# A change to a kernel

A Trainium2 kernel in raw Bass. Each change is traced through the code before it is run; then its result is given, and at the end why.

## The inputs

The reference program's inputs, by name, type and shape:

~~~text
L0_attn_x: float32 [16, 256, 128]
L0_attn_W_qkv: float32 [3072, 128]
L0_attn_b_qkv: float32 [3072]
L0_attn_W_o: float32 [128, 1024]
L0_attn_b_o: float32 [128]
L0_ffn_w_gate: int32 [384, 128]
L0_ffn_w_up: int32 [384, 128]
L0_ffn_w_down: int32 [128, 384]
L1_attn_W_qkv: float32 [128, 384]
L1_attn_b_qkv: float32 [384]
L1_attn_W_out: float32 [128, 128]
L1_attn_b_out: float32 [128]
L1_ffn_w_gate: int32 [384, 128]
L1_ffn_w_up: int32 [384, 128]
L1_ffn_w_down: int32 [128, 384]
L2_attn_Wq: float32 [128, 128]
L2_attn_Wk: float32 [128, 128]
L2_attn_Wv: float32 [128, 128]
L2_ffn_router_w: float32 [128, 4]
L2_ffn_router_b: float32 [4]
L2_ffn_wq: float32 [4, 128, 128]
L2_ffn_bq: float32 [4, 128]
L2_ffn_wk: float32 [4, 128, 128]
L2_ffn_bk: float32 [4, 128]
L2_ffn_wv: float32 [4, 128, 128]
L2_ffn_bv: float32 [4, 128]
L2_ffn_wo: float32 [4, 128, 128]
L2_ffn_bo: float32 [4, 128]
L3_attn_qkv_w: float32 [128, 384]
L3_attn_qkv_b: float32 [384]
L3_attn_out_w: float32 [128, 128]
L3_attn_out_b: float32 [128]
L3_ffn_k0: bool [256, 512]
L3_ffn_k1: bool [512, 512]
L3_ffn_k2: bool [512, 128]
L3_ffn_s0: float32 []
L3_ffn_s1: float32 []
L3_ffn_s2: float32 []
~~~

## The kernel

This version passes the check below. Parts that the changes do not touch are left out, as marked.

~~~python
from contextlib import ExitStack
import numpy as np
import concourse.bass as bass
from concourse import mybir
F32 = mybir.dt.float32
BF16 = mybir.dt.bfloat16
I32 = mybir.dt.int32
U8 = mybir.dt.uint8
ALU = mybir.AluOpType
ACT = mybir.ActivationFunctionType
AX_X = mybir.AxisListType.X
P = 128
D = 128
BATCHES = 16
SEQ = 256
# ... lines 16 to 18 left out
HEADS = 16
HD = 8
SLOT = 32
PAIRS = HEADS // 2
GROUP_ROWS = 64
MASK_ROW = 48
MAX_ROW = 49
ZERO_ROW = 51
LEAD = 4
EXPERTS = 4
# ... lines 29 to 32 left out
FREQS = D // 2 + 1
# ... lines 34 to 37 left out
class Plan:
    def __init__(self, jobs, weights, unroll, first, rounds, drain, misc_uses=()):
        self.jobs, self.weights, self.unroll, self.first = jobs, weights, unroll, first
        self.rounds, self.drain, self.misc_uses = rounds, drain, misc_uses
# ... lines 42 to 45 left out
        self.wq, self.wk, self.wv, self.wo, self.bq, self.bk, self.bqk, self.bv, self.bo = wq, wk, wv, wo, bq, bk, bqk, bv, bo
        self.bo_parts, self.wq2, self.wk2, self.rot_bias, self.tables = bo_parts, wq2, wk2, rot_bias, tables
        self.router, self.router_b, self.exp_scale, self.ones_value = router, router_b, exp_scale, ones_value
# ... lines 49 to 53 left out
def stage(nc, ctx, name):
    held = []
    def sem(n):
        held.append(ctx.enter_context(nc.semaphore(f"{name}_{n}")))
        return held[-1]
    def sb(n, shape, dt=F32):
        return ctx.enter_context(nc.sbuf_tensor(f"{name}_{n}", shape, dt))
# ... lines 61 to 76 left out
def batch_stats(dve, m, b):
    for t in range(2):
        last = dve.bn_stats(m.stats2[:, b, t, :], m.x32[:, b, t, :])
    return last
def group_stats(dve, m, g):
    for k in range(4):
        last = dve.bn_stats(m.stats4[:, g, k, :], m.x4[:, g, k, :])
# ... lines 84 to 86 left out
        sem, sb, begin = stage(nc, ctx, name)
# ... lines 88 to 92 left out
        mean, dif, var, root, rstd, tmp, guarded, shift = (small[:, k, :] for k in range(8))
        stats_done, dve_step, guarded_ready, root_ready = sem("stats_done"), sem("dve_step"), sem("guarded_ready"), sem("root_ready")
# ... lines 95 to 167 left out
        self.plan, self.at = plan, at
        self.turns = turns
        self.past = turns * plan.unroll if turns is not None else 0
    def has(self, off):
        return 0 <= self.at + off < self.plan.jobs
    def known(self, off, least=0):
        return self.at + off >= least
    def n(self, off, per=1, plus=0):
        return self.past * per + ((self.at + off) * per + plus)
    def parity(self, off):
        return (self.at + off) % 2
    def quarter(self, off):
        return (self.at + off) % 4
    def expert(self, off):
        return (self.at + off) % self.plan.weights
    def batch(self, off):
        b = (self.at + off) // self.plan.weights
        return b if self.turns is None else self.turns * (self.plan.unroll // self.plan.weights) + b
# ... lines 186 to 189 left out
        step = self.at + off - uses[mine][1]
# ... lines 191 to 194 left out
def wait_alone(engine, sem, value, passed):
    engine.wait_ge(sem, value)
    engine.sem_inc(passed, 1)
def pipeline(engine, plan, step):
    for at in range(-LEAD, plan.first):
        step(Step(plan, at, None))
    with engine.Fori(0, plan.rounds) as turns:
        for u in range(plan.unroll):
            step(Step(plan, plan.first + u, turns))
    for at in range(plan.first + plan.rounds * plan.unroll, plan.jobs + plan.drain):
# ... lines 205 to 212 stand in the diff
        projections = 2 if rotary else 1
        raw = sb("raw", [P, projections, 2, SEQ])
        turned = sb("turned", [P, 2, SEQ]) if rotary else None
        rest = sb("rest", [P, 2, SEQ])
        parts = sb("parts", [P, 2, 3, SEQ], BF16)
# ... lines 218 to 226 stand in the diff
        yT = sb("yT", [P, SEQ])
        psS = [ctx.enter_context(nc.psum_tensor(f"{name}_psS{k}", [P, 512], F32)) for k in range(2)]
        psT = [ctx.enter_context(nc.psum_tensor(f"{name}_psT{k}", [P, 512], F32)) for k in range(2)]
        psO = [ctx.enter_context(nc.psum_tensor(f"{name}_psO{k}", [P, 512], F32)) for k in range(2)]
        shared = [ctx.enter_context(nc.psum_tensor(f"{name}_shared{k}", [P, 512], F32)) for k in range(2)]
        scratch = nc.dram_tensor(f"{name}_scratch", (2, 2, 3, P, SEQ), BF16, kind="Internal").ap()
        stats_done = sem("stats_done")
        ones_set, mask_cleared, tokens_ready = sem("ones_set"), sem("mask_cleared"), sem("tokens_ready")
        sp_passed, pool_passed = sem("sp_passed"), sem("pool_passed")
        misc_full = [sem("misc_full0"), sem("misc_full1")]
        misc_taken = [sem("misc_taken0"), sem("misc_taken1")]
        turned_ready, raw_ready, high_ready = sem("turned_ready"), sem("raw_ready"), sem("high_ready")
        rest_ready, middle_ready = sem("rest_ready"), sem("middle_ready")
# ... lines 240 to 251 stand in the diff
        def wait_taken_alone(engine, s, kind, off, passed):
            bank, count = s.use(kind, off)
            wait_alone(engine, misc_taken[bank], count, passed)
        def wait_full(engine, s, kind, off):
            bank, count = s.use(kind, off)
            engine.wait_ge(misc_full[bank], count)
            return shared[bank], misc_taken[bank]
        block = begin()
        @block.sync
        def _(sp):
# ... lines 262 to 304 stand in the diff
            pe.wait_ge(ones_set, 1)
            if clear_mask:
                pe.wait_ge(mask_cleared, 32)
            def fill(s, kind, off):
                bank, count = s.use(kind, off)
                if s.turns is not None or count > 1:
                    pe.wait_ge(misc_taken[bank], count - 1)
                return shared[bank], misc_full[bank]
            def project_qk(s, kind, wq, wk):
                pe.wait_ge(tokens_ready, s.n(3, 1, 1))
                ps, full = fill(s, kind, 3)
                xc = xcur[:, s.quarter(3), :]
# ... lines 317 to 395 stand in the diff
                    mm = pe.matmul(ps[:, t * D:(t + 1) * D], yT[:, t * P:(t + 1) * P], w.wo[:, e, :], start=False, stop=True)
                mm.then_inc(full, 1)
# ... lines 398 to 423 stand in the diff
            def copy_qk(s, kind, which):
                ps, taken = wait_full(act, s, kind, 3)
                if which == 0 and s.known(3, 1):
                    if rotary:
# ... lines 428 to 430 left out
                e = s.expert(3)
                for k in range(2):
                    bias = w.rot_bias[:, 2 * which + k:2 * which + k + 1] if rotary else (w.bq, w.bk)[k][:, e:e + 1]
# ... lines 434 to 476 stand in the diff
            for i in range(2):
                last = dve.memset(values[:, :, :, 8 * i:8 * i + 8, 9 * i + HD:9 * i + HD + 1], w.ones_value)
# ... lines 479 to 518 stand in the diff
                                                     scalar=m.gate[:, b, t, e:e + 1], in1=m.x32[:, b, t, :],
                                                     op0=ALU.mult, op1=ALU.add)
                else:
# ... lines 522 to 541 stand in the diff
            def tokens(s):
                if s.known(4, 4):
                    wait_taken_alone(pool, s, "v", 0, pool_passed)
                pool.tensor_copy(xcur[:, s.quarter(4), :], m.xT16[:, s.batch(4), :]).then_inc(tokens_ready, 1)
# ... lines 546 to 554 left out
            def split(s):
# ... lines 556 to 561 left out
                if s.known(3, 1):
                    wait_alone(pool, parts_saved, s.n(3, 16), pool_passed)
                pool.tensor_copy(parts[:, :, 0, :], whole).then_inc(high_ready, 1)
                wait_alone(pool, high_ready, s.n(3, 1, 1), pool_passed)
                pool.tensor_tensor(rest[:, :, :], whole, parts[:, :, 0, :], ALU.subtract).then_inc(rest_ready, 1)
                wait_alone(pool, rest_ready, s.n(3, 1, 1), pool_passed)
# ... lines 568 to 593 stand in the diff
    plan = Plan(jobs=jobs, weights=L0_PAIRS, unroll=L0_PAIRS, first=L0_PAIRS + 2,
                           rounds=BATCHES - 2, drain=2)
    with ExitStack() as ctx:
# ... lines 597 to 603 stand in the diff
        negmax = sb("negmax", [P, 2, 4])
        sums = sb("sums", [P, 2, 4])
        rsum = sb("rsum", [P, 2, 4])
        zT = sb("zT", [P, 2, SEQ])
# ... lines 608 to 614 stand in the diff
        pv_ready, zT_ready, out_done, x_updated = sem("pv_ready"), sem("zT_ready"), sem("out_done"), sem("x_updated")
        out_step, pool_passed, stats_done = sem("out_step"), sem("pool_passed"), sem("stats_done")
        block = begin()
        @block.sync
        def _(sp):
            for dst, src in m.later_loads:
# ... lines 621 to 627 stand in the diff
                        wait_alone(pool, v_projected, s.n(2), pool_passed)
                    pool.tensor_copy(xcur[:, :], m.xT16[:, s.batch(2), :]).then_inc(tokens_ready, 1)
                if s.has(-1):
                    wait_alone(pool, rsum_ready, s.n(-1, 1, 1), pool_passed)
                    if s.known(-1, 2):
                        wait_alone(pool, pv_ready, s.n(-1, 1, -1), pool_passed)
                    pool.tensor_tensor(vr[:, s.parity(-1), :, :], v[:, s.parity(-1), :, :],
                                       rsum[:, s.parity(-1), :].unsqueeze(2).to_broadcast([P, 4, L0_HD]), ALU.mult).then_inc(vr_ready, 1)
# ... lines 636 to 655 stand in the diff
                    pe.wait_ge(tokens_ready, s.batch(1) + 1)
                if s.known(1, 1):
                    pe.wait_ge(q_ready, s.n(1))
                    pe.wait_ge(k_ready, s.n(1))
                pe.matmul(psQ[:, 0:SEQ], w.wq[:, p * P:(p + 1) * P], xcur[:, :], start=True, stop=True)
                pe.matmul(psQ[:, SEQ:512], w.wk[:, p * P:(p + 1) * P], xcur[:, :], start=True, stop=True).then_inc(qk_projected, 1)
                if s.known(1, 1):
                    pe.wait_ge(v_ready, s.n(1))
                for t in range(2):
                    mm = pe.matmul(psV[:, t * P:(t + 1) * P], xcur[:, t * P:(t + 1) * P], w.wv[:, p * P:(p + 1) * P], start=True, stop=True)
                mm.then_inc(v_projected, 1)
            def prob_values(s):
                b = s.parity(-1)
                pe.wait_ge(vr_ready, s.n(-1, 1, 1))
                if s.known(-1, 1):
                    pe.wait_ge(zT_ready, s.n(-1))
                for h in range(2):
                    pe.matmul(psZ[64 * h:64 * h + 64, P:SEQ], vr[:, b, 2 * h + 1, :], probs[:, b, h, SEQ:384], start=True, stop=False,
                              tile_position=(0, 64 * h), skip_group_check=True)
                for h in range(2):
                    mm = pe.matmul(psZ[64 * h:64 * h + 64, 0:SEQ], vr[:, b, 2 * h, :], probs[:, b, h, 0:SEQ], start=False, stop=True,
                                   tile_position=(0, 64 * h), skip_group_check=True)
                mm.then_inc(pv_ready, 1)
            def project_out(s):
# ... lines 680 to 683 left out
                for t in range(2):
                    mm = pe.matmul(psX[:, t * D:(t + 1) * D], zT[:, b, t * P:(t + 1) * P], w.wo[:, p, :],
                                   start=(p == 0 and t == 0), stop=False, skip_group_check=True)
                mm.then_inc(out_step, 1)
                if p == L0_PAIRS - 1:
                    for t in range(2):
                        mm = pe.matmul(psX[:, t * D:(t + 1) * D], m.ones[:, :], w.bo[:, :], start=False, stop=True, skip_group_check=True)
# ... lines 691 to 701 stand in the diff
                    prob_values(s)
# ... lines 703 to 716 stand in the diff
                        act.wait_ge(negmax_ready, s.n(0, 2, h + 1))
                        if h == 0 and s.known(0, 2):
                            act.wait_ge(pv_ready, s.n(0, 1, -1))
                        act.activation(probs[:, a, h, 0:SEQ], psS[a][h][:, 0:SEQ], ACT.Exp, bias=negmax[:, a, 2 * h:2 * h + 1],
# ... lines 721 to 723 left out
                if s.has(-1):
                    act.wait_ge(pv_ready, s.n(-1, 1, 1))
                    if s.known(-1, 2):
                        act.wait_ge(out_step, s.n(-1, 1, -1))
                    act.activation(zT[:, s.parity(-1), :], psZ[:, 0:SEQ], ACT.Copy).then_inc(zT_ready, 1)
# ... lines 729 to 735 stand in the diff
                    a = s.parity(0)
                    for h in range(2):
                        dve.wait_ge(scores_ready, s.n(0, 2, h + 1))
                        if s.known(0, 2):
                            dve.wait_ge(exp_done, s.n(0, 2, h - 3))
# ... lines 741 to 752 left out
                if s.has(-2) and s.expert(-2) == L0_PAIRS - 1:
                    b = s.batch(-2)
                    dve.wait_ge(out_done, b + 1)
                    dve.tensor_tensor(m.x16[:, b, :], psX[:, 0:SEQ], m.x16[:, b, :], ALU.add).then_inc(x_updated, 1)
                    dve.wait_ge(x_updated, b + 1)
# ... lines 758 to 768 stand in the diff
                dve.tensor_tensor(v[:, c, :, :].rearrange("p (h t) d -> p t h d", h=2),
                                  psV[:, 0:SEQ].rearrange("p (t h d) -> p t h d", t=2, h=2),
                                  w.bv[:, p * P:(p + 1) * P].rearrange("p (h d) -> p h d", h=2).unsqueeze(1).to_broadcast([P, 2, 2, L0_HD]),
                                  ALU.add).then_inc(v_ready, 1)
            pipeline(dve, plan, step)
def swiglu(nc, m, name, w):
    with ExitStack() as ctx:
        sem, sb, begin = stage(nc, ctx, name)
        silu = sb("silu", [P, 2, 512])
        hidden = sb("hidden", [P, 2, HCH, 512])
        pb = lambda n: ctx.enter_context(nc.psum_tensor(f"{name}_{n}", [P, 512], F32))
# ... lines 780 to 782 left out
        stats_done = sem("stats_done")
        block = begin()
        plan = Plan(jobs=GROUPS, weights=1, unroll=2, first=2, rounds=(GROUPS - 3) // 2, drain=1)
# ... lines 786 to 810 left out
            def step(s):
                if s.has(0):
                    for c in range(HCH):
                        act.wait_ge(projected, s.n(0, HCH, c + 1))
                        if s.known(0, 1) or c >= 2:
                            act.wait_ge(hidden_ready, s.n(0, HCH, c - 1))
                        b = bank(s, c)
                        act.activation(silu[:, b, :], gate[b][:, :], ACT.Silu).then_inc(silu_ready, 1)
# ... lines 819 to 837 left out
def sign_mlp(nc, m, w):
    CH = FF3 // P
    with ExitStack() as ctx:
        sem, sb, begin = stage(nc, ctx, "mlp")
        h0 = sb("h0", [P, 2, CH, 512])
        h1 = sb("h1", [P, CH, 512])
        pb = lambda n: ctx.enter_context(nc.psum_tensor(f"mlp_{n}", [P, 512], F32))
# ... lines 845 to 847 left out
        plan = Plan(jobs=GROUPS, weights=1, unroll=2, first=2, rounds=(GROUPS - 4) // 2, drain=1)
# ... lines 849 to 877 left out
            def step(s):
                for c in range(CH):
                    if s.has(1):
                        act.wait_ge(p0, s.n(1, CH, c + 1))
                        if c == 0 and s.known(1, 2):
                            act.wait_ge(p1, s.n(1, CH, -CH))
                        act.activation(h0[:, s.parity(1), c, :], banks0[c % 2][:, :], ACT.Relu, scale=w.s[:, 0:1]).then_inc(h0_ready, 1)
# ... lines 885 to 887 left out
            def step(s):
                for c in range(CH):
                    if c == 2 and s.has(-1):
                        g = s.batch(-1)
                        dve.wait_ge(out_ready, s.n(-1, 1, 1))
                        dve.scalar_tensor_tensor(out=m.xg[:, g, :], in0=out[s.parity(-1)][:, :], scalar=w.s[:, 2:3], in1=m.xg[:, g, :],
                                                 op0=ALU.mult, op1=ALU.add).then_inc(x_updated, 1)
                    if s.has(0):
                        dve.wait_ge(p1, s.n(0, CH, c + 1))
                        if c == 0 and s.known(0, 1):
                            dve.wait_ge(out_ready, s.n(0))
                        dve.tensor_scalar(h1[:, c, :], banks1[c % 2][:, :], w.s[:, 1:2], 0.0, ALU.mult, ALU.max).then_inc(h1_ready, 1)
            pipeline(dve, plan, step)
def fourier_attention(nc, m, w):
    F2 = 2 * FREQS
    with ExitStack() as ctx:
        sem, sb, begin = stage(nc, ctx, "fft")
        xcur = sb("xcur", [P, 2, SEQ])
# ... lines 906 to 913 left out
        qT = sb("qT", [FREQS, 2, SEQ])
# ... lines 915 to 918 left out
        pb = lambda n: ctx.enter_context(nc.psum_tensor(f"fft_{n}", [P, 512], F32))
        psP, psQ, psC, psX = [pb("psP0"), pb("psP1")], pb("psQ"), pb("psC"), pb("psX")
        tokens_ready, projected, kqv_ready, dve_step, power_ready, size_ready = (
            sem("tokens_ready"), sem("projected"), sem("kqv_ready"), sem("dve_step"), sem("power_ready"), sem("size_ready"))
# ... lines 923 to 925 left out
        pool_passed, across_ready, stats_done = sem("pool_passed"), sem("across_ready"), sem("stats_done")
        block = begin()
        plan = Plan(jobs=BATCHES, weights=1, unroll=2, first=3, rounds=(BATCHES - 6) // 2, drain=0)
# ... lines 929 to 933 left out
            def step(s):
                if s.has(3):
                    if s.known(3, 2):
                        wait_alone(pool, projected, s.n(1, 1, 1), pool_passed)
                    pool.tensor_copy(xcur[:, s.parity(3), :], m.xT16[:, s.batch(3), :]).then_inc(tokens_ready, 1)
# ... lines 939 to 1059 left out
        sem, sb, begin = stage(nc, ctx, "router")
# ... lines 1061 to 1072 left out
        psT = ctx.enter_context(nc.psum_tensor("router_psT", [P, 512], F32))
# ... lines 1074 to 1159 left out
        rows = []
# ... lines 1161 to 1163 left out
        for row in rows:
            sp.dma_start(row, m.ones_bf[:, 0:4 * PAIRS * SEQ // P]).then_inc(rows_set, 16)
        sp.wait_ge(rows_set, 16 * len(rows))
def load(nc, m, a):
    W = Weights
    ctx = m.ctx
    sb = lambda n, s, dt=F32: ctx.enter_context(nc.sbuf_tensor(n, s, dt))
# ... lines 1171 to 1178 left out
    m.identity, m.identity_bf, m.ones = sb("identity", [P, P]), sb("identity_bf", [P, P], BF16), sb("ones", [P, P])
    m.causal, m.upto = sb("causal", [P, P], BF16), sb("upto", [P, SEQ])
# ... lines 1181 to 1184 left out
    m.mask_dram = nc.dram_tensor("mask_dram", (BATCHES, EXPERTS, SEQ), BF16, kind="Internal").ap()
    m.stackq, m.stackk = sb("stackq", [P, 4, PAIRS, SEQ], BF16), sb("stackk", [P, 4, PAIRS, SEQ], BF16)
    m.ones_bf = sb("ones_bf", [P, P], BF16)
    m.values = sb("values", [P, 2, 2, HEADS, SLOT])
    loads = []
    def held(name, shape, src, dt=F32):
        t = sb(name, shape, dt)
        full = t[tuple(slice(None) for _ in shape)]
# ... lines 1193 to 1199 left out
    rows, row_loads = [], []
# ... lines 1201 to 1204 left out
    l0_loads = len(loads)
# ... lines 1206 to 1230 left out
    m.l0_loaded, m.rest_loaded = ctx.enter_context(nc.semaphore("l0_loaded")), ctx.enter_context(nc.semaphore("rest_loaded"))
    m.l0_loads = 16 * (l0_loads + 1)
# ... lines 1233 to 1235 left out
        sem, _, begin = stage(nc, inner, "load")
# ... lines 1237 to 1267 left out
    def prepare():
        with ExitStack() as inner:
            sem, _, begin = stage(nc, inner, "prepare")
            made, folded, split_step = sem("made"), sem("folded"), sem("split_step")
            psF = inner.enter_context(nc.psum_tensor("prepare_psF", [P, 512], F32))
# ... lines 1273 to 1346 left out
    scale = np.array([np.float32(HD ** -0.5), 1.0])
# ... lines 1348 to 1403 left out
~~~

## The check

Each version is built for the chip and then run in the instruction-level simulator with its race detector on. The run must end, and the outputs must be finite and agree with the reference within bounds. A version can fail by a data race, a semaphore race, a deadlock, NaN or inf, wrong values, a read of memory that it has not written, or a refusal by the build. The simulator fills memory that was never written with NaN and refuses most reads of bytes that still belong to an earlier tile.

## Change 1, to the kernel above

~~~diff
--- before.py
+++ after.py
@@ -205,8 +205,8 @@
         step(Step(plan, at, None))
 def attention8(nc, m, name, w, weights=1, rotary=False, masked=False, clear_mask=False):
     jobs, unroll, first = BATCHES * weights, 4, 4
-    plan = Plan(jobs, weights, unroll, first, rounds=(jobs - LEAD - first) // unroll, drain=1)
-    plan.misc_uses = [("m1", 0), ("o", -1), ("v", 1), ("y", -1), ("qk", 3)] + ([("qk2", 3)] if rotary else []) + [("m0", 1), ("out", -1)]
+    plan = Plan(jobs, weights, unroll, first, rounds=(jobs - LEAD - first) // unroll, drain=2)
+    plan.misc_uses = [("qk", 3)] + ([("qk2", 3)] if rotary else []) + [("o", -2), ("m", 0), ("y", -2), ("out", -2), ("v", 0)]
     with ExitStack() as ctx:
         sem, sb, begin = stage(nc, ctx, name)
         xcur = sb("xcur", [P, 4, SEQ])
@@ -218,9 +218,9 @@
         stackq, stackk, values = m.stackq, m.stackk, m.values
         probs = sb("probs", [P, HEADS, 2 * SEQ])
         rowmax = sb("rowmax", [P, 2, HEADS, 2])
-        maxdif = sb("maxdif", [P, 2, 2, 8])
-        negmax = sb("negmax", [P, 2, 2, 2, 2, 4], BF16)
-        negmaxT = sb("negmaxT", [16, 2, SEQ], BF16)
+        maxdif = sb("maxdif", [P, 2, HEADS])
+        negmax = sb("negmax", [P, 2, 2, 2, PAIRS], BF16)
+        negmaxT = sb("negmaxT", [2 * HEADS, SEQ], BF16)
         oT = sb("oT", [P, 2, SEQ])
         rden = sb("rden", [P, 2, 2, 8])
         y = sb("y", [P, 2, D])
@@ -240,12 +240,14 @@
         parts_ready, parts_saved, stack_ready = sem("parts_ready"), sem("parts_saved"), sem("stack_ready")
         scores_ready, max_done = sem("scores_ready"), sem("max_done")
         negmax_step, negmax_ready = sem("negmax_step"), sem("negmax_ready")
-        maxrow_ready = [sem("maxrow_ready0"), sem("maxrow_ready1")]
+        maxrow_ready = sem("maxrow_ready")
         shifted_ready, exp_done = sem("shifted_ready"), sem("exp_done")
         pv_ready, oT_ready, rden_ready = sem("pv_ready"), sem("oT_ready"), sem("rden_ready")
-        stack_inc = 16 * (12 + (2 if masked else 0))
-        def group_of(u):
-            return u // 8, u // 4 % 2, u % 4
+        stack_inc = 16 * (12 + (1 if masked else 0))
+        def place(h):
+            return h // 4 % 2, 4 * (h // 8) + h % 4
+        def shifted_head(u):
+            return (-1, u + 4) if u < 12 else (0, u - 12)
         def wait_taken(engine, s, kind, off):
             bank, count = s.use(kind, off)
             engine.wait_ge(misc_taken[bank], count)
@@ -262,43 +264,48 @@
             if clear_mask:
                 for r in (0, GROUP_ROWS):
                     sp.dma_start(stackk[r + MASK_ROW:r + MASK_ROW + 1, :, :, :], stackk[r + ZERO_ROW:r + ZERO_ROW + 1, :, :, :]).then_inc(mask_cleared, 16)
-            def max_rows(s, off, half):
-                wait_taken_alone(sp, s, f"m{half}", off, sp_passed)
+            def max_rows(s):
+                wait_taken_alone(sp, s, "m", 0, sp_passed)
+                if s.known(0, 1):
+                    wait_alone(sp, shifted_ready, s.n(0, HEADS), sp_passed)
                 for g in range(2):
                     r = GROUP_ROWS * g + MAX_ROW
-                    sp.dma_start(stackq[r:r + 2, s.quarter(off), 4 * half:4 * half + 4, :],
-                                 negmaxT[8 * g:8 * g + 8, half, :]).then_inc(maxrow_ready[half], 16)
+                    sp.dma_start(stackq[r:r + 2, s.quarter(0), :, :], negmaxT[HEADS * g:HEADS * (g + 1), :]).then_inc(maxrow_ready, 16)
             def save(s):
-                wait_alone(sp, parts_ready, s.n(2, 1, 1), sp_passed)
-                if s.known(2, 1):
+                wait_alone(sp, parts_ready, s.n(3, 1, 1), sp_passed)
+                if s.known(3, 2):
                     wait_alone(sp, stack_ready, s.n(2, stack_inc), sp_passed)
-                sp.dma_start(scratch[s.parity(2)].rearrange("qk part p t -> p qk part t"),
+                sp.dma_start(scratch[s.parity(3)].rearrange("qk part p t -> p qk part t"),
                              parts[:, :, :, :]).then_inc(parts_saved, 16)
-            def stack(s):
+            def stacks(s, qk):
                 b = s.quarter(2)
-                wait_alone(sp, parts_saved, s.n(2, 16, 16), sp_passed)
-                if s.known(2, 4):
-                    wait_alone(sp, shifted_ready, s.n(-2, HEADS, HEADS), sp_passed)
+                if qk == 0:
+                    wait_alone(sp, parts_saved, s.n(2, 16, 16), sp_passed)
+                    if s.known(2, 1):
+                        wait_alone(sp, stack_ready, s.n(2, stack_inc), sp_passed)
+                    if s.known(2, 4):
+                        wait_alone(sp, shifted_ready, s.n(-2, HEADS, HEADS), sp_passed)
                 src = scratch[s.parity(2)].rearrange("qk part (g d h) t -> qk part g d h t", g=2, h=PAIRS)
                 for g in range(2):
                     for repeats, part, row in ((3, 0, 0), (2, 1, 24), (1, 2, 40)):
                         rows = slice(GROUP_ROWS * g + row, GROUP_ROWS * g + row + 8 * repeats)
-                        sp.dma_start(stackq[rows, b, :, :], src[0, part, g, :, :, :].unsqueeze(0).to_broadcast([repeats, HD, PAIRS, SEQ])).then_inc(stack_ready, 16)
-                        sp.dma_start(stackk[rows, b, :, :], src[1, 0:repeats, g, :, :, :]).then_inc(stack_ready, 16)
-                    if masked:
-                        row = m.mask_dram[s.batch(2), s.expert(2)]
-                        r = GROUP_ROWS * g + MASK_ROW
-                        sp.dma_start(stackk[r:r + 1, b, :, :],
-                                     row.unsqueeze(0).unsqueeze(0).to_broadcast([1, PAIRS, SEQ])).then_inc(stack_ready, 16)
+                        if qk == 0:
+                            sp.dma_start(stackq[rows, b, :, :], src[0, part, g, :, :, :].unsqueeze(0).to_broadcast([repeats, HD, PAIRS, SEQ])).then_inc(stack_ready, 16)
+                        else:
+                            sp.dma_start(stackk[rows, b, :, :], src[1, 0:repeats, g, :, :, :]).then_inc(stack_ready, 16)
+                if masked and qk == 1:
+                    row = m.mask_dram[s.batch(2), s.expert(2)]
+                    sp.dma_start(stackk[MASK_ROW:P:GROUP_ROWS, b, :, :],
+                                 row.unsqueeze(0).unsqueeze(0).to_broadcast([2, PAIRS, SEQ])).then_inc(stack_ready, 16)
             def step(s):
                 if s.has(2):
+                    stacks(s, 0)
+                if s.has(0):
+                    max_rows(s)
+                if s.has(2):
+                    stacks(s, 1)
+                if s.has(3):
                     save(s)
-                if s.has(0):
-                    max_rows(s, 0, 1)
-                if s.has(2):
-                    stack(s)
-                if s.has(1):
-                    max_rows(s, 1, 0)
             pipeline(sp, plan, step)
         @block.tensor
         def _(pe):
@@ -317,79 +324,81 @@
                 pe.matmul(ps[:, 0:SEQ], wq[:, s.expert(3), :], xc, start=True, stop=True)
                 pe.matmul(ps[:, SEQ:2 * SEQ], wk[:, s.expert(3), :], xc, start=True, stop=True).then_inc(full, 1)
             def project_v(s):
-                ps, full = fill(s, "v", 1)
+                ps, full = fill(s, "v", 0)
                 for t in range(2):
-                    mm = pe.matmul(ps[:, t * D:(t + 1) * D], xcur[:, s.quarter(1), t * P:(t + 1) * P],
-                                   w.wv[:, s.expert(1), :], start=True, stop=True)
+                    mm = pe.matmul(ps[:, t * D:(t + 1) * D], xcur[:, s.quarter(0), t * P:(t + 1) * P],
+                                   w.wv[:, s.expert(0), :], start=True, stop=True)
                 mm.then_inc(full, 1)
             def scores_part(s, u, t):
-                half, i, j = group_of(u)
-                r, pr, b = GROUP_ROWS * i, 4 * half + j, s.quarter(1)
+                i, pr = place(u)
+                r, b = GROUP_ROWS * i, s.quarter(1)
                 return pe.matmul(psS[u % 2][:, t * SEQ:(t + 1) * SEQ], stackq[r:r + MAX_ROW, b, pr, t * P:(t + 1) * P],
                                  stackk[r:r + MAX_ROW, b, pr, :], start=True, stop=True, tile_position=(r, 0))
             def shifted_part(s, u, t):
-                half, i, j = group_of(u)
-                r, pr, b = GROUP_ROWS * (1 - i), 4 * half + j, s.quarter(0)
+                off, h = shifted_head(u)
+                i, pr = place(h)
+                r, b = GROUP_ROWS * i, s.quarter(off)
                 return pe.matmul(psT[u % 2][:, t * SEQ:(t + 1) * SEQ], stackk[r:r + ZERO_ROW, b, pr, t * P:(t + 1) * P],
                                  stackq[r:r + ZERO_ROW, b, pr, :], start=True, stop=True, tile_position=(r, 0))
             def score_pair(s, u):
+                off, h = shifted_head(u)
                 if s.has(1):
                     if u == 0:
                         pe.wait_ge(stack_ready, s.n(1, stack_inc, stack_inc))
                     if s.known(1, 1) or u >= 2:
                         pe.wait_ge(max_done, s.n(1, HEADS, u - 1))
-                if s.has(0):
-                    if u % 8 == 0:
-                        pe.wait_ge(maxrow_ready[u // 8], s.n(0, 32, 32))
-                    if s.known(0, 1) or u >= 2:
-                        pe.wait_ge(exp_done, s.n(0, HEADS, u - 1))
+                if s.has(off):
+                    if h == 0:
+                        pe.wait_ge(maxrow_ready, s.n(0, 32, 32))
+                    if s.known(off, 1) or h >= 2:
+                        pe.wait_ge(exp_done, s.n(off, HEADS, h - 1))
                 for t in range(2):
                     if s.has(1):
                         a = scores_part(s, u, t)
                         if t == 1:
                             a.then_inc(scores_ready, 1)
-                    if s.has(0):
+                    if s.has(off):
                         b = shifted_part(s, u, t)
                         if t == 1:
                             b.then_inc(shifted_ready, 1)
-            def prob_values(s, off, k):
+            def prob_values(s, k):
                 half, i = k // 2, k % 2
                 if k == 0:
-                    wait_taken(pe, s, "v", off)
-                pe.wait_ge(exp_done, s.n(off, HEADS, 4 * k + 4))
-                if i == 0 and s.known(off, 1):
-                    pe.wait_ge(oT_ready, s.n(off, 2, half - 1))
+                    wait_taken(pe, s, "v", -1)
+                pe.wait_ge(exp_done, s.n(-1, HEADS, 4 * k + 4))
+                if i == 0 and s.known(-1, 1):
+                    pe.wait_ge(oT_ready, s.n(-1, 2, half - 1))
                 for t in range(2):
                     for j in range(4):
-                        mm = pe.matmul(psO[half][SLOT * j:SLOT * (j + 1), 0:SEQ], values[:, s.parity(off), t, 8 * i + 4 * half + j, :],
+                        mm = pe.matmul(psO[half][SLOT * j:SLOT * (j + 1), 0:SEQ], values[:, s.parity(-1), t, 8 * i + 4 * half + j, :],
                                        probs[:, 4 * k + j, t * SEQ:(t + 1) * SEQ], start=(t == 0 and i == 0), stop=(t == 1 and i == 1),
                                        tile_position=(0, SLOT * j), skip_group_check=True)
                 mm.then_inc(pv_ready, 1)
             def turn_output(s):
-                pe.wait_ge(oT_ready, s.n(-1, 2, 2))
-                ps, full = fill(s, "o", -1)
+                pe.wait_ge(oT_ready, s.n(-2, 2, 2))
+                ps, full = fill(s, "o", -2)
                 for t in range(2):
                     for half in range(2):
                         c = (2 * t + half) * P
                         mm = pe.transpose(ps[:, c:c + P], oT[:, half, t * P:(t + 1) * P], m.identity[:, :])
                 mm.then_inc(full, 1)
-            def turn_max(s, off, half):
-                pe.wait_ge(negmax_ready, s.n(off, 2, half + 1))
-                ps, full = fill(s, f"m{half}", off)
+            def turn_max(s):
+                pe.wait_ge(negmax_ready, s.n(0, 1, 1))
+                ps, full = fill(s, "m", 0)
                 for t in range(2):
-                    mm = pe.transpose(ps[0:16, 0:P].bitcast(BF16)[:, t * P:(t + 1) * P],
-                                      negmax[:, half, t, :, :, :].rearrange("p g a h -> p (g a h)"), m.identity_bf[:, :])
+                    mm = pe.transpose(ps[0:2 * HEADS, 0:P].bitcast(BF16)[:, t * P:(t + 1) * P],
+                                      negmax[:, t, :, :, :].rearrange("p g a h -> p (g a h)"), m.identity_bf[:, :])
                 mm.then_inc(full, 1)
             def turn_y(s):
-                wait_taken(pe, s, "o", -1)
-                ps, full = fill(s, "y", -1)
+                wait_taken(pe, s, "o", -2)
+                ps, full = fill(s, "y", -2)
                 for t in range(2):
                     mm = pe.transpose(ps[:, t * P:(t + 1) * P], y[:, t, :], m.identity[:, :])
                 mm.then_inc(full, 1)
             def project_out(s):
-                wait_taken(pe, s, "y", -1)
-                ps, full = fill(s, "out", -1)
-                e = s.expert(-1)
+                wait_taken(pe, s, "y", -2)
+                ps, full = fill(s, "out", -2)
+                e = s.expert(-2)
                 for t in range(2):
                     for k in range(3):
                         pe.matmul(ps[:, t * D:(t + 1) * D], m.ones_bf[:, 0:P], w.bo_parts[:, k, e, :], start=(k == 0), stop=False)
@@ -398,26 +407,22 @@
             def step(s):
                 for u in range(HEADS):
                     score_pair(s, u)
-                    if u == 2 and s.has(-1):
-                        prob_values(s, -1, 3)
-                    if u == 4 and s.has(0):
-                        turn_max(s, 0, 1)
-                    if u == 5 and s.has(-1):
-                        turn_output(s)
-                    if u in (6, 10, 14) and s.has(0):
-                        prob_values(s, 0, (u - 6) // 4)
-                    if u == 7 and s.has(1):
-                        project_v(s)
-                    if u == 8 and s.has(-1):
-                        turn_y(s)
-                    if u == 9 and s.has(3):
+                    if u == 0 and s.has(3):
                         project_qk(s, "qk", w.wq, w.wk)
                         if rotary:
                             project_qk(s, "qk2", w.wq2, w.wk2)
-                    if u == 10 and s.has(1):
-                        turn_max(s, 1, 0)
-                    if u == 12 and s.has(-1):
+                    if u == 2 and s.has(-2):
+                        turn_output(s)
+                    if u % 4 == 3 and s.has(-1):
+                        prob_values(s, u // 4)
+                    if u == 4 and s.has(0):
+                        turn_max(s)
+                    if u == 6 and s.has(-2):
+                        turn_y(s)
+                    if u == 9 and s.has(-2):
                         project_out(s)
+                    if u == 12 and s.has(0):
+                        project_v(s)
             pipeline(pe, plan, step)
         @block.scalar
         def _(act):
@@ -434,43 +439,43 @@
                     c = act.activation(raw[:, which, k, :], ps[:, k * SEQ:(k + 1) * SEQ], ACT.Identity, bias=bias)
                 c.then_inc(taken, 1)
             def exponential(s, u):
-                act.wait_ge(shifted_ready, s.n(0, HEADS, u + 1))
-                if u % 4 == 0 and s.known(0, 1):
-                    act.wait_ge(pv_ready, s.n(0, 4, u // 4 - 3))
-                act.activation(probs[:, u, :], psT[u % 2][:, :], ACT.Exp, scale=w.exp_scale).then_inc(exp_done, 1)
+                off, h = shifted_head(u)
+                if not s.has(off):
+                    return
+                act.wait_ge(shifted_ready, s.n(off, HEADS, h + 1))
+                if h % 4 == 0 and s.known(off, 1):
+                    act.wait_ge(pv_ready, s.n(off, 4, h // 4 - 3))
+                act.activation(probs[:, h, :], psT[u % 2][:, :], ACT.Exp, scale=w.exp_scale).then_inc(exp_done, 1)
             def copy_oT(s, off, half):
                 act.wait_ge(pv_ready, s.n(off, 4, 2 * half + 2))
                 if s.known(off, 1):
                     wait_taken(act, s, "o", off - 1)
                 act.activation(oT[:, half, :], psO[half][:, 0:SEQ], ACT.Copy).then_inc(oT_ready, 1)
-            def copy_max(s, off, half):
-                ps, taken = wait_full(act, s, f"m{half}", off)
-                if s.known(off, 1):
-                    act.wait_ge(maxrow_ready[half], s.n(off, 32))
-                act.activation(negmaxT[:, half, :], ps[0:16, 0:P].bitcast(BF16), ACT.Copy).then_inc(taken, 1)
+            def copy_max(s):
+                ps, taken = wait_full(act, s, "m", 0)
+                if s.known(0, 1):
+                    act.wait_ge(maxrow_ready, s.n(0, 32))
+                act.activation(negmaxT[:, :], ps[0:2 * HEADS, 0:P].bitcast(BF16), ACT.Copy).then_inc(taken, 1)
             def copy_yT(s):
-                ps, taken = wait_full(act, s, "y", -1)
-                if s.known(-1, 1):
-                    wait_taken(act, s, "out", -2)
+                ps, taken = wait_full(act, s, "y", -2)
+                if s.known(-2, 1):
+                    wait_taken(act, s, "out", -3)
                 act.activation(yT[:, :], ps[:, 0:SEQ], ACT.Copy).then_inc(taken, 1)
             def step(s):
                 for u in range(HEADS):
-                    if u == 4 and s.has(0):
-                        copy_max(s, 0, 1)
-                    if u == 8 and s.has(-1):
+                    if u == 0 and s.has(-2):
+                        copy_oT(s, -2, 1)
+                    if u == 5 and s.has(0):
+                        copy_max(s)
+                    if u == 7 and s.has(-2):
                         copy_yT(s)
-                    if u == 11 and s.has(1):
-                        copy_max(s, 1, 0)
-                    if s.has(0):
-                        exponential(s, u)
-                    if u == 2 and s.has(-1):
-                        copy_oT(s, -1, 1)
-                    if u == 9 and s.has(3):
+                    exponential(s, u)
+                    if u == 1 and s.has(3):
                         copy_qk(s, "qk", 0)
                         if rotary:
                             copy_qk(s, "qk2", 1)
-                    if u == 11 and s.has(0):
-                        copy_oT(s, 0, 0)
+                    if u == 8 and s.has(-1):
+                        copy_oT(s, -1, 0)
             pipeline(act, plan, step)
         @block.vector
         def _(dve):
@@ -479,40 +484,40 @@
             last.then_inc(ones_set, 1)
             def maxima(s, u):
                 dve.wait_ge(scores_ready, s.n(1, HEADS, u + 1))
-                if u % 8 == 0 and s.known(1, 2):
-                    dve.wait_ge(negmax_ready, s.n(1, 2, u // 8 - 3))
+                if u == 0 and s.known(1, 2):
+                    dve.wait_ge(negmax_ready, s.n(1, 1, -1))
                 dve.tensor_reduce(rowmax[:, s.parity(1), u, :], psS[u % 2][:, :].rearrange("p (t k) -> p t k", t=2),
                                   AX_X, ALU.max).then_inc(max_done, 1)
             def write_values(s):
-                ps, taken = wait_full(dve, s, "v", 1)
-                if s.known(1, 2):
-                    dve.wait_ge(pv_ready, s.n(1, 4, -4))
-                e = s.expert(1)
+                ps, taken = wait_full(dve, s, "v", 0)
+                if s.known(0, 2):
+                    dve.wait_ge(pv_ready, s.n(0, 4, -4))
+                e = s.expert(0)
                 for i in range(2):
-                    of = slice(D // 2 * (1 - i), D // 2 * (2 - i))
-                    put = dve.tensor_tensor(values[:, s.parity(1), :, 8 * i:8 * i + 8, 9 * i:9 * i + HD],
+                    of = slice(D // 2 * i, D // 2 * (i + 1))
+                    put = dve.tensor_tensor(values[:, s.parity(0), :, 8 * i:8 * i + 8, 9 * i:9 * i + HD],
                                             ps[:, 0:2 * D].rearrange("p (t c) -> p t c", t=2)[:, :, of].rearrange("p t (h d) -> p t h d", d=HD),
                                             w.bv[:, e, of].rearrange("p (h d) -> p h d", d=HD).unsqueeze(1).to_broadcast([P, 2, 8, HD]), ALU.add)
                 put.then_inc(taken, 1)
             def normalise(s):
-                ps, taken = wait_full(dve, s, "o", -1)
-                if s.known(-1, 1):
-                    wait_taken(dve, s, "y", -2)
+                ps, taken = wait_full(dve, s, "o", -2)
+                if s.known(-2, 1):
+                    wait_taken(dve, s, "y", -3)
                 o = ps[:, :].rearrange("p (t h c) -> p t h c", t=2, c=SLOT)
                 for i in range(2):
                     r = dve.reciprocal(rden[:, i, :, :], o[:, :, :, 9 * i + HD])
                 r.then_inc(rden_ready, 1)
-                dve.wait_ge(rden_ready, s.n(-1, 1, 1))
+                dve.wait_ge(rden_ready, s.n(-2, 1, 1))
                 for i in range(2):
-                    of = slice(D // 2 * (1 - i), D // 2 * (2 - i))
+                    of = slice(D // 2 * i, D // 2 * (i + 1))
                     u = dve.tensor_tensor(y[:, :, of].rearrange("p t (h d) -> p t h d", d=HD), o[:, :, :, 9 * i:9 * i + HD],
                                           rden[:, i, :, :].unsqueeze(3).to_broadcast([P, 2, 8, HD]), ALU.mult)
                 u.then_inc(taken, 1)
             def add_output(s):
-                ps, taken = wait_full(dve, s, "out", -1)
-                if s.known(-1, 1):
-                    wait_taken(dve, s, "out", -2)
-                b, e = s.batch(-1), s.expert(-1)
+                ps, taken = wait_full(dve, s, "out", -2)
+                if s.known(-2, 1):
+                    wait_taken(dve, s, "out", -3)
+                b, e = s.batch(-2), s.expert(-2)
                 if masked:
                     for t in range(2):
                         u = dve.scalar_tensor_tensor(out=m.x32[:, b, t, :], in0=ps[:, t * D:(t + 1) * D],
@@ -522,20 +527,20 @@
                     u = dve.tensor_tensor(m.x16[:, b, :], ps[:, 0:SEQ], m.x16[:, b, :], ALU.add)
                 u.then_inc(taken, 1)
             def output_stats(s):
-                wait_taken(dve, s, "out", -1)
-                batch_stats(dve, m, s.batch(-1)).then_inc(stats_done, 1)
+                wait_taken(dve, s, "out", -2)
+                batch_stats(dve, m, s.batch(-2)).then_inc(stats_done, 1)
             def step(s):
                 for u in range(HEADS):
                     if s.has(1):
                         maxima(s, u)
-                    if u == 6 and s.has(-1):
+                    if u == 3 and s.has(-2):
                         normalise(s)
-                    if u == 8 and s.has(1):
+                    if u == 10 and s.has(-2):
+                        add_output(s)
+                    if u == 11 and s.has(-2) and s.expert(-2) == weights - 1:
+                        output_stats(s)
+                    if u == 13 and s.has(0):
                         write_values(s)
-                    if u == 13 and s.has(-1):
-                        add_output(s)
-                    if u == 14 and s.has(-1) and s.expert(-1) == weights - 1:
-                        output_stats(s)
             pipeline(dve, plan, step)
         @block.gpsimd
         def _(pool):
@@ -568,26 +573,31 @@
                 pool.tensor_copy(parts[:, :, 1, :], rest[:, :, :]).then_inc(middle_ready, 1)
                 wait_alone(pool, middle_ready, s.n(3, 1, 1), pool_passed)
                 pool.tensor_tensor(parts[:, :, 2, :], rest[:, :, :], parts[:, :, 1, :], ALU.subtract).then_inc(parts_ready, 1)
-            def split_max(s, off, half):
-                wait_alone(pool, max_done, s.n(off, HEADS, 8 * half + 8), pool_passed)
-                if s.known(off, 1):
-                    wait_taken_alone(pool, s, f"m{half}", off - 1, pool_passed)
-                mx = rowmax[:, s.parity(off), 8 * half:8 * half + 8, :].rearrange("p (g h) t -> p t g h", g=2)
-                dif = maxdif[:, half, :, :].rearrange("p t (g h) -> p t g h", g=2)
-                pool.tensor_scalar(negmax[:, half, :, :, 0, :], mx, -1.0, None, ALU.mult).then_inc(negmax_step, 1)
-                wait_alone(pool, negmax_step, s.n(off, 4, 2 * half + 1), pool_passed)
-                pool.tensor_tensor(dif, mx, negmax[:, half, :, :, 0, :], ALU.add).then_inc(negmax_step, 1)
-                wait_alone(pool, negmax_step, s.n(off, 4, 2 * half + 2), pool_passed)
-                pool.tensor_scalar(negmax[:, half, :, :, 1, :], dif, -1.0, None, ALU.mult).then_inc(negmax_ready, 1)
+            def split_max(s):
+                wait_alone(pool, max_done, s.n(0, HEADS, HEADS), pool_passed)
+                if s.known(0, 1):
+                    wait_taken_alone(pool, s, "m", -1, pool_passed)
+                for i in range(2):
+                    mx = rowmax[:, s.parity(0), :, :].rearrange("p (c g j) t -> p g t c j", c=2, g=2)[:, i, :, :, :]
+                    high = negmax[:, :, i, 0, :].rearrange("p t (c j) -> p t c j", c=2)
+                    last = pool.tensor_scalar(high, mx, -1.0, None, ALU.mult)
+                last.then_inc(negmax_step, 1)
+                wait_alone(pool, negmax_step, s.n(0, 2, 1), pool_passed)
+                for i in range(2):
+                    mx = rowmax[:, s.parity(0), :, :].rearrange("p (c g j) t -> p g t c j", c=2, g=2)[:, i, :, :, :]
+                    high = negmax[:, :, i, 0, :].rearrange("p t (c j) -> p t c j", c=2)
+                    dif = maxdif[:, :, 8 * i:8 * i + 8].rearrange("p t (c j) -> p t c j", c=2)
+                    last = pool.tensor_tensor(dif, mx, high, ALU.add)
+                last.then_inc(negmax_step, 1)
+                wait_alone(pool, negmax_step, s.n(0, 2, 2), pool_passed)
+                pool.tensor_scalar(negmax[:, :, :, 1, :], maxdif[:, :, :].rearrange("p t (g h) -> p t g h", g=2), -1.0, None, ALU.mult).then_inc(negmax_ready, 1)
             def step(s):
                 if s.has(0):
-                    split_max(s, 0, 1)
+                    split_max(s)
+                if s.has(3):
+                    split(s)
                 if s.has(4):
                     tokens(s)
-                if s.has(1):
-                    split_max(s, 1, 0)
-                if s.has(3):
-                    split(s)
             pipeline(pool, plan, step)
 def attention64(nc, m, w):
     jobs = BATCHES * L0_PAIRS
@@ -597,7 +607,7 @@
         sem, sb, begin = stage(nc, ctx, "a64")
         xcur = sb("xcur", [P, SEQ])
         qT = sb("qT", [P, 2, SEQ])
-        kT = sb("kT", [P, 2, 2, SEQ])
+        kT = sb("kT", [P, 2, SEQ])
         v = sb("v", [P, 2, 4, L0_HD])
         vr = sb("vr", [P, 2, 4, L0_HD])
         probs = sb("probs", [P, 2, 2, 384])
@@ -608,7 +618,7 @@
         pb = lambda n: ctx.enter_context(nc.psum_tensor(f"a64_{n}", [P, 512], F32))
         psQ, psV, psZ, psX = pb("psQ"), pb("psV"), pb("psZ"), pb("psX")
         psS = [[pb(f"psS{a}{h}") for h in range(2)] for a in range(2)]
-        preset, tokens_ready = sem("preset"), sem("tokens_ready")
+        tokens_ready = sem("tokens_ready")
         qk_projected, q_ready, k_ready = sem("qk_projected"), sem("q_ready"), sem("k_ready")
         v_projected, v_ready, scores_ready, negmax_ready = sem("v_projected"), sem("v_ready"), sem("scores_ready"), sem("negmax_ready")
         exp_done, rsum_ready, vr_ready = sem("exp_done"), sem("rsum_ready"), sem("vr_ready")
@@ -621,7 +631,6 @@
                 sp.dma_start(dst, src).then_inc(m.rest_loaded, 16)
         @block.gpsimd
         def _(pool):
-            pool.memset(kT[:, :, :, :], 0.0).then_inc(preset, 1)
             def step(s):
                 if s.has(2) and (s.at + 2) % L0_PAIRS == 0:
                     if s.known(2, 1):
@@ -636,20 +645,25 @@
             pipeline(pool, plan, step)
         @block.tensor
         def _(pe):
-            pe.wait_ge(preset, 1)
             pe.wait_ge(m.l0_loaded, m.l0_loads)
-            def scores(s, h):
+            def scores(s):
                 a = s.parity(0)
-                if h == 0:
-                    pe.wait_ge(q_ready, s.n(0, 1, 1))
-                    pe.wait_ge(k_ready, s.n(0, 1, 1))
+                pe.wait_ge(q_ready, s.n(0, 1, 1))
+                pe.wait_ge(k_ready, s.n(0, 1, 1))
                 if s.known(0, 2):
-                    pe.wait_ge(exp_done, s.n(0, 2, h - 3))
-                ps = psS[a][h]
-                pe.matmul(ps[:, 0:P], m.identity_bf[:, :], m.causal[:, :], start=True, stop=False, skip_group_check=True)
-                pe.matmul(ps[:, 0:SEQ], kT[:, a, h, 0:P], qT[:, a, :], start=False, stop=True, skip_group_check=True)
-                pe.matmul(ps[:, SEQ:384], kT[:, a, h, P:SEQ], qT[:, a, P:SEQ], start=True, stop=False, skip_group_check=True)
-                pe.matmul(ps[:, SEQ:384], m.identity_bf[:, :], m.causal[:, :], start=False, stop=True, skip_group_check=True).then_inc(scores_ready, 1)
+                    pe.wait_ge(exp_done, s.n(0, 2, -2))
+                for h in range(2):
+                    diagonal = psS[a][h][:, :].rearrange("p (t c) -> p t c", t=2)[:, :, 0:P]
+                    pe.matmul(diagonal, m.identity_bf[:, :], m.causal[:, :].unsqueeze(1).to_broadcast([P, 2, P]),
+                              start=True, stop=False, skip_group_check=True)
+                for h in range(2):
+                    r = slice(64 * h, 64 * h + 64)
+                    pe.matmul(psS[a][h][:, 0:SEQ], kT[r, a, 0:P], qT[r, a, :], start=False, stop=False,
+                              tile_position=(64 * h, 0), skip_group_check=True)
+                for h in range(2):
+                    r = slice(64 * h, 64 * h + 64)
+                    pe.matmul(psS[a][h][:, SEQ:384], kT[r, a, P:SEQ], qT[r, a, P:SEQ], start=False, stop=True,
+                              tile_position=(64 * h, 0), skip_group_check=True).then_inc(scores_ready, 1)
             def project(s):
                 p = s.expert(1)
                 if p == 0:
@@ -691,11 +705,9 @@
                     mm.then_inc(out_done, 1)
             def step(s):
                 if s.has(0):
-                    scores(s, 0)
+                    scores(s)
                 if s.has(1):
                     project(s)
-                if s.has(0):
-                    scores(s, 1)
                 if s.has(-2):
                     project_out(s)
                 if s.has(-1):
@@ -703,14 +715,7 @@
             pipeline(pe, plan, step)
         @block.scalar
         def _(act):
-            act.wait_ge(m.l0_loaded, m.l0_loads)
-            def step(s):
-                if s.has(1):
-                    act.wait_ge(qk_projected, s.n(1, 1, 1))
-                    if s.known(1, 2):
-                        act.wait_ge(scores_ready, s.n(1, 2, -2))
-                    p = s.expert(1)
-                    act.activation(qT[:, s.parity(1), :], psQ[:, 0:SEQ], ACT.Identity, bias=w.bqk[:, p, 0:1]).then_inc(q_ready, 1)
+            def step(s):
                 if s.has(0):
                     a = s.parity(0)
                     for h in range(2):
@@ -729,7 +734,6 @@
             pipeline(act, plan, step)
         @block.vector
         def _(dve):
-            dve.wait_ge(preset, 1)
             dve.wait_ge(m.l0_loaded, m.l0_loads)
             def step(s):
                 if s.has(0):
@@ -758,11 +762,11 @@
                     batch_stats(dve, m, b).then_inc(stats_done, 1)
             def take_kv(s):
                 c, p = s.parity(1), s.expert(1)
-                dve.wait_ge(q_ready, s.n(1, 1, 1))
-                for h in range(2):
-                    r = slice(64 * h, 64 * h + 64)
-                    k = dve.tensor_scalar(kT[r, c, h, :], psQ[r, SEQ:512], w.bqk[r, p, 1:2], None, ALU.add)
-                k.then_inc(k_ready, 1)
+                dve.wait_ge(qk_projected, s.n(1, 1, 1))
+                if s.known(1, 2):
+                    dve.wait_ge(scores_ready, s.n(1, 2, -2))
+                dve.tensor_scalar(qT[:, c, :], psQ[:, 0:SEQ], w.bqk[:, p, 0:1], None, ALU.add).then_inc(q_ready, 1)
+                dve.tensor_scalar(kT[:, c, :], psQ[:, SEQ:512], w.bqk[:, p, 1:2], None, ALU.add).then_inc(k_ready, 1)
                 dve.wait_ge(v_projected, s.n(1, 1, 1))
                 if s.known(1, 2):
                     dve.wait_ge(vr_ready, s.n(1, 1, -1))
~~~

### Trace

1. Hunks in order.
 - Plan: drain 1→2, new `misc_uses` order (banks `shared`, semaphores `misc_full/misc_taken`).
 - `maxdif`, `negmax`, `negmaxT`: reshaped, no half axis.
 - Semaphores: one `maxrow_ready`; `stack_inc` 12+1 if masked; `place`, `shifted_head`.
 - SP: `max_rows`, `save(3)`, `stacks(qk)`.
 - PE: head maps, `prob_values(-1)`, output chain at -2, `project_v` at 0.
 - ACT, DVE, Pool: the same moves; values no longer swap groups.
 - attention64: `kT` loses its zero-padded head axis, `preset` goes, scores become 64-row tiles, `qT` moves from ACT to DVE.

2. Does the range of steps cover every job? With weights=1, jobs=16 and rounds=(16-8)//4=2: static -4..3, rolled 4..11, static 12..17. At 17, offset -2 is job 15. The last rolled step 11 has tokens for job 15. The smallest job named in the loop is 4-3=1. Closed by `drain=2`.

3. Does PE fill in the `misc_uses` order? PE order: u=0 qk (qk2), u=2 o, u=4 m, u=6 y, u=9 out, u=12 v. The list reads qk, qk2, o, m, y, out, v, with offsets 3, 3, -2, 0, -2, -2, 0. They agree. The body of `use` is left out; the old list had odd and even lengths too (7 and 8), and the new ones are 6 and 7. Reuse of a bank is held by `pe.wait_ge(misc_taken[bank], count - 1)`, so takers on ACT and DVE increment serially.

4. Head order. `place(h)` gives group h//4%2 and pair 4*(h//8)+h%4. For u=5: group 1, pair 1. Shifted u=0 is head 4, group 1, while score u=0 is group 0; u=12 is head 0, group 0, while score 12 is group 1. So concurrent row tiles differ, and they write psT and psS, different banks. The Trainium skill's PSUM page forbids different row tiles in one bank at once. On psS[1], u=3 (tile 0) and u=5 (tile 64) are parted by `max_done`; on psT[0], u=10 (head 14) and u=12 (head 0) by `exp_done >= 16*at-1`, which covers head 14 of job at-1.

5. Do probabilities meet the right values? k=2*half+i reads probs 4k+j, head 8*half+4*i+j, group i, pair 4*half+j. `values` index 8*i+4*half+j now comes from columns 64*i, and `normalise` writes back to 64*i. The old swap matched the old `1 - i` in `shifted_part`, also removed. Consistent.

6. Maximum path. `rowmax` index splits as (c g j)=8c+4g+j, as `place` does. `high` is negmax[t,g,0,4c+j]; `dif` is maxdif[t,8g+4c+j]; the last operation writes negmax[t,g,1,h]. All patterns have at most three free dims, all operands are in SBUF. The flattened width is 2*2*8=32=2*HEADS; the transpose gives [32,128] bf16 twice into 256 bf16 of `ps[0:32, 0:P]`, even aligned runs. `negmaxT[16g:16g+16]` is (a,h), landing on stackq rows 49+a, pair h, 4096 elements on each side.
 Pool reads across cores? Each operation stays in its partitions; a core runs its share in order, so the second half's `negmax_step` increment also covers the first. Counts 2J+1 and 2J+2 match two increments per job.
 Reuse: `negmax` and `maxdif` wait for m of J-1; `negmaxT` waits for `maxrow_ready` 32J; `rowmax` parity waits for `negmax_ready` J-1.

7. Can SP deadlock by waiting in `max_rows` for `shifted_ready` 16*at? Those heads are at PE u=0..11 of step at. PE first waits for `maxrow_ready` of job at at u=12, so the order is u=11, DMA, u=12. The k stacks of job at+2 are issued after that and are needed at step at+1, u=0. No cycle, only a stall. PE u=4 needs `split_max`, which needs maxima of job at, finished in step at-1.

8. Stack and scratch. Each job issues 6 q and 6 k DMAs of 16, plus one mask DMA: 12 or 13, as `stack_inc` says. `stacks(0)` waits for all increments of jobs up to at+1 before any of job at+2, so no sum mixes jobs. Slot (at+2)%4 last held job at-2; its 16 shifted heads are awaited. Mask rows 48:128:64 are 48 and 112, the step being on dim 0. `save(3)` writes scratch parity at+3, last read by the stacks of at+1, awaited by `stack_ready` (at+2)*inc. Pool waits for `parts_saved` 16*(at+3) before refilling `parts`.

9. `xcur`: tokens of job at+4 overwrite slot at%4, which `project_v` now reads in this same step. Is that a race? Pool awaits "v" of job at taken, which follows the PE read; PE then reads tokens at step at+1. `project_v` needs no later token, so no cycle.

10. PE/ACT/DVE order in a middle step at=6. ACT u=0 copies oT half 1 of job 4 (pv k=3 at PE step 5, u=15); PE u=2 turns it; DVE u=3 normalises; PE u=6 turns y; ACT u=7 copies; PE u=9 projects; DVE u=10 adds. `prob_values` of job 5: k=0 needs heads 0..3 from step 5; k=1 at u=7 needs ACT u=0..3; k=2 at u=11 needs ACT u=4..7; k=3 at u=15 needs ACT u=8..11. Each is issued earlier. ACT u=5 needs PE u=4; ACT u=8 needs pv k=1 at PE u=7.
 Reuse of psO: k=0 waits for oT 2J-1 and k=2 for 2J; ACT increments in that order. oT half 0 of job 5 waits for "o" of job 4, taken at DVE u=3. `probs` head 4k waits for pv 4J+k-3, the previous job's k. `values` parity J waits for pv 4J-4. All close.

11. First and last trips. At -3, qk of job 0 waits for tokens 1. At 0, shifted heads 0..3 of job 0 start at u=12; at 16, heads 4..15 of job 15 run under off=-1 and `prob_values` completes; at 17 only the output chain runs. The `s.has(off)` guards agree on PE and ACT.

12. attention64 scores. `diagonal` covers columns 0:128 and 256:384 with start=True. Then 0:256 with start=False adds on 0:128 and overwrites 128:256, whose bits the bank-wide clear left clear; 256:384 adds. This follows the rule of the Trainium skill's PSUM page. Do the 64-row tiles share a bank? Head 0 uses psS[a][0], head 1 psS[a][1]; no. The other operand is `qT[r, ...]`, same rows, so the zero padding is not needed and every kT byte is written by one `tensor_scalar`. Two `scores_ready` increments per job remain; `exp_done` 2J-2 frees both banks.

13. Does removing `preset` or ACT's `l0_loaded` wait leave a reader uncovered? The memset and both waits go together. ACT's printed work reads PSUM and `negmax` only; DVE still waits for `l0_loaded` before `w.bqk`. DVE waits for `qk_projected` J+1 and `scores_ready` 2J-2 before both qT and kT; PE refills psQ only after `q_ready` and `k_ready`. Each DVE operation has one PSUM tensor and a [P,1] scalar, which is legal. The call site of `take_kv` is left out; PE issues both scores before `project`, and its scores wait only on earlier-step results, so neither position within DVE's step shown here forms a cycle.

14. Weighing. No fault was found. The riskiest new access is the tokens write to `xcur` in the step where `project_v` reads that slot, closed by `wait_taken_alone(pool, s, "v", 0, pool_passed)`. The row-tiled scores in attention64 come next, closed by separate banks per head. The remaining doubt lies in the unseen `use` and in the builder. The forecast is a pass.

Verdict before the run: it passes the check (chance of passing: 86 in 100).

### Result

The version passed the check. It also gave the right result on a Trainium2 chip.

## Why change 1 passed

A near version failed with a semaphore race:

~~~text
SemaphoreRace: SP (I-3555) increments semaphore 176:a1_stack_ready from 192 to 208 and is not ordered after PE (I-3908)'s wait for it >= 192, which can be met by SP (I-3538) (incremented it to 16), SP (I-3539) (incremented it to 32), SP (I-3540) (incremented it to 48), SP (I-3541) (incremented it to 64), SP (I-3542) (incremented it to 80), SP (I-3543) (incremented it to 96), SP (I-3544) (incremented it to 112), SP (I-3545) (incremented it to 128), SP (I-3546) (incremented it to 144), SP (I-3547) (incremented it to 160), SP (I-3548) (incremented it to 176), SP (I-3549) (incremented it to 192) and also by SP (I-3539) (incremented it to 32), SP (I-3540) (incremented it to 48), SP (I-3541) (incr [cut]
~~~

From that version to this one:

~~~diff
--- before.py
+++ after.py
@@ -282,4 +282,6 @@
                 if qk == 0:
                     wait_alone(sp, parts_saved, s.n(2, 16, 16), sp_passed)
+                    if s.known(2, 1):
+                        wait_alone(sp, stack_ready, s.n(2, stack_inc), sp_passed)
                     if s.known(2, 4):
                         wait_alone(sp, shifted_ready, s.n(-2, HEADS, HEADS), sp_passed)
@@ -493,5 +495,5 @@
                 e = s.expert(0)
                 for i in range(2):
-                    of = slice(D // 2 * (1 - i), D // 2 * (2 - i))
+                    of = slice(D // 2 * i, D // 2 * (i + 1))
                     put = dve.tensor_tensor(values[:, s.parity(0), :, 8 * i:8 * i + 8, 9 * i:9 * i + HD],
                                             ps[:, 0:2 * D].rearrange("p (t c) -> p t c", t=2)[:, :, of].rearrange("p t (h d) -> p t h d", d=HD),
@@ -508,5 +510,5 @@
                 dve.wait_ge(rden_ready, s.n(-2, 1, 1))
                 for i in range(2):
-                    of = slice(D // 2 * (1 - i), D // 2 * (2 - i))
+                    of = slice(D // 2 * i, D // 2 * (i + 1))
                     u = dve.tensor_tensor(y[:, :, of].rearrange("p t (h d) -> p t h d", d=HD), o[:, :, :, 9 * i:9 * i + HD],
                                           rden[:, i, :, :].unsqueeze(3).to_broadcast([P, 2, 8, HD]), ALU.mult)
~~~

`stack_ready` was easiest to break. Each job's 12 stack DMAs (13 if masked) raise it by 16 apiece, and PE waits for the running total with `pe.wait_ge(stack_ready, s.n(1, stack_inc, stack_inc))`. If the next job's DMAs may be in flight too, their increments can fill that total while an earlier DMA is still missing.

The near version lacked `if s.known(2, 1): wait_alone(sp, stack_ready, s.n(2, stack_inc), sp_passed)` in `stacks`. Its message says so: PE's wait for >= 192 is job 0's total of 12 x 16, met by I-3538 to I-3549, but also by another set. I-3555, raising 192 to 208, is the thirteenth increment, so likely job 1's first q-stack DMA.

The similar wait in `save` comes too late. It is skipped for job 1 by `s.known(3, 2)`, and at step -1 it follows both `stacks` calls for job 1.

In the passing version SP waits for every increment of jobs up to at+1 before issuing any of job at+2. The rule comes from the message, and the Trainium skill's DMA page gives the hazard: two DMAs in flight on one semaphore can pass a wait before the first has landed. The near version on a chip is not run.

The trace in hindsight. Step 8 decided it: it says `stacks(0)` "waits for all increments of jobs up to at+1 before any of job at+2". Recounted, `s.n(2, stack_inc)` is (at+2) x `stack_inc`, which covers exactly jobs 0 to at+1, with 12 or 13 DMAs each. Step 14 ranked the `xcur` write and the attention64 tiles as riskiest instead, though step 8 had closed the real risk.

Step 3 rested on the left-out body of `use`, and step 13 on the left-out call of `take_kv`; the pass leaves no fault showing at either in the simulator, and the chip run gave the right result too.

To carry over. When one job's DMAs on a shared semaphore are split or moved earlier, check that the issuing engine waits for the previous job's full count, or for something ordered after the consumer's wait for that count, before the next job's first increment, and that this wait also holds for the first jobs.
